# A change to a kernel

A Trainium2 kernel in raw Bass. Each change is traced through the code before it is run; then its result is given, and at the end why.

## The inputs

From the reference program:

~~~python
kernel_name = 'mk_gnn_resnorm_d4_gnn_r16_1fafc5'
~~~

The reference program's inputs, by name, type and shape:

~~~text
x: float32 [3125, 96]
src: int32 [53125]
dst: int32 [53125]
edge_attr_32: float32 [53125, 32]
L1_gnn_W1_msg: float32 [96, 96]
L1_gnn_W1_edge: float32 [32, 96]
L1_gnn_W1_root: float32 [96, 96]
L1_gnn_b1: float32 [96]
L1_gnn_W2_msg: float32 [96, 96]
L1_gnn_W2_edge: float32 [32, 96]
L1_gnn_W2_root: float32 [96, 96]
L1_gnn_b2: float32 [96]
L3_gnn_W1: float32 [96, 96]
L3_gnn_b1: float32 [96]
L3_gnn_gn_weight: float32 [96]
L3_gnn_gn_bias: float32 [96]
L3_gnn_gn_mean_scale: float32 [96]
L3_gnn_W2: float32 [96, 96]
L3_gnn_b2: float32 [96]
~~~

## The kernel

This version passes the check below. Parts that the changes do not touch are left out, as marked.

~~~python
import concourse.bass as bass
from concourse import mybir
from contextlib import ExitStack, contextmanager
F32 = mybir.dt.float32
F16 = mybir.dt.float16
BF16 = mybir.dt.bfloat16
I32 = mybir.dt.int32
ALU = mybir.AluOpType
ACT = mybir.ActivationFunctionType
X_AXIS = mybir.AxisListType.X
N, F, E = 3125, 96, 53125
P = 125
T = N // P
C = E // P
SRC_MID = N // 2
YS = 16.0
LO = 2048.0
NEG = -3.0e38
MAGIC = 1.5 * 2.0 ** 23
W = 5
S = P // W
NW = N // W
Q = 128
GN = -(-NW // Q)
WIN = 125
HOT = P + 1
# ... lines 27 to 29 left out
SPARE = 1800
# ... lines 31 to 34 left out
ATW = N + 3
BLK = 4
BANK = 512
G = 5
GE = G * P
HB = 5
EPS = 1e-5
ET = 128
NE_T = 416
EP = NE_T * ET
CH = 104
GT = 4
GW = GT * ET
IT = 16
N_IT = NE_T // IT
FROM_POOL = 11
CHUNKS = tuple(range(3 * h, 3 * h + 3) for h in range(7)) + (range(21, 25),)
NC = len(CHUNKS)
SLOTS = (0, 3, 6, 9)
RING = 13
# ... lines 55 to 60 stand in the diff
AE = 4 * 32
HP = 80
NPREP = 50
DEEP = 3
PREP = 32 * E // (HP * NPREP)
WHOLE = P // 16 * 16
class Chain:
    def __init__(self, eng, sem):
        self.eng, self.sem, self.n = eng, sem, 0
    def __call__(self, ins):
        self.n += 1
        ins.then_inc(self.sem, 1)
        self.eng.wait_ge(self.sem, self.n)
# ... lines 74 to 76 left out
    def sem(name):
        made.append(nc.alloc_semaphore(name=name))
        return made[-1]
# ... lines 80 to 82 left out
def build(nc, x, src, dst, src_cols, ea_t, w, out):
    top = ExitStack()
    with top:
        def keep(name, shape, dt):
            return top.enter_context(nc.sbuf_tensor(name, shape, dt))
        def sem(name):
            return top.enter_context(nc.semaphore(name))
        table = keep("counts", [128, T, ATW], F16)
        at = table[0:P, :, :]
        ident = keep("ident", [128, 128], F32)
        ident16 = keep("ident16", [128, 128], F16)
        dinv = keep("dinv", [P, T], F32)
        dinv_lo = keep("dinv_lo", [P, T], F32)
        dsqrt = keep("dsqrt", [P, T], F32)
        has_in = keep("has_in", [P, T], F32)
        end_idx = keep("end_idx", [128, T], I32)
        ends = keep("ends", [P, 3, T], F32)
        rows16 = keep("rows16", [128, T, 2 * F], F16)
        ev_d = nc.dram_tensor("edge_values", (2 * E + 2 * WIN, 3), F16).ap()
        start_d = nc.dram_tensor("window_starts", (1, GN * Q), I32).ap()
        mask_d = nc.dram_tensor("segment_mask", (1, EP), BF16).ap()
        src_d = nc.dram_tensor("sources", (1, EP), F16).ap()
        y_d = nc.dram_tensor("messages", (N, 2 * F), F16).ap()
        root_d = nc.dram_tensor("root_parked", (P, T, F), F32).ap()
        scan_d = nc.dram_tensor("running_max", (EP + 1, F), F32).ap()
        xs_d = nc.dram_tensor("state_parked", (P, T, F), F32).ap()
        ctx = dict(nc=nc, sem=sem, at=at, table=table, ident=ident, ident16=ident16, dinv=dinv, dinv_lo=dinv_lo, dsqrt=dsqrt,
                   has_in=has_in, end_idx=end_idx, ends=ends, start_d=start_d, ev_d=ev_d, mask_d=mask_d, src_d=src_d, y_d=y_d,
                   root_d=root_d, scan_d=scan_d, w=w, src_cols=src_cols)
        ctx["idx_all"] = keep("idx_all", [ET, NE_T], I32)
        ctx["ea_t"] = ea_t
        ctx["ea_d"] = nc.dram_tensor("attr_halves", (2, 32, E), F16).ap()
        ctx["deg"] = keep("deg", [P, T], F32)
        ctx["rows16"] = rows16
        y = rows16[0:P, :, :]
        rows = keep("conv_rows", [128, T, 2 * F], F16)
        ctx["conv_rows"] = rows
        xs = rows[:, :, :].bitcast(F32)[0:P, :, :]
        build_counts(ctx, src, dst, xs, x)
# ... lines 122 to 145 stand in the diff
def bc(ap, n):
    return ap.unsqueeze(2).to_broadcast([ap.shape[0], ap.shape[1], n])
def node_view(dram):
    return dram.rearrange("(t p) f -> p t f", p=P)
def build_counts(c, src, dst, xs, x):
    nc, at, table, ident, ident16 = c["nc"], c["at"], c["table"], c["ident"], c["ident16"]
    deg = c["deg"]
    with ExitStack() as st:
        sem = st.enter_context(phase_semaphores(nc))
        def sb(name, shape, dt=F32):
            return st.enter_context(nc.sbuf_tensor(f"b_{name}", shape, dt))
        def spare(k, cols, dt, rows=P, skip=0):
            wide = 1 if dt in (F16, BF16) else 2
            a = table[0:rows, k, SPARE + skip:SPARE + skip + wide * cols]
            return a if dt == F16 else a.bitcast(dt)
        low, hot = sb("low", [WIN, 2, S, 128], F16), sb("hot", [WIN, 2, S, HOT], F16)
# ... lines 162 to 164 left out
        lane = sb("lane", [128, 128], F16)
        row_no = sb("row_no", [128, 1])
        ident25 = sb("ident25", [128, 128], F16)
        minus = sb("minus", [1, 2, WIN], F16)
        base_of = sb("base_of", [128, GN * Q], F16)
        tri = sb("tri", [P, P])
        ones = sb("ones", [P, 2], F16)
# ... lines 172 to 181 left out
        below = spare(6, GN * Q, F16)
        neq, mask, src16 = spare(7, C, F32), spare(8, C, BF16), spare(9, C, F16)
        ev = spare(10, 3 * C, F16).rearrange("p (c a) -> p c a", a=3)
        rows = table[:, 11:11 + GN, SPARE:SPARE + 3 * WIN].rearrange("p g (e a) -> p g e a", a=3)
        dst_row = [spare(16 + g, C, I32, Q) for g in range(GN)]
        signs = [spare(16 + g, C, F16, Q, 2 * C) for g in range(GN)]
        by_tile = spare(21, GT * ET, I32, CH).rearrange("t (c p) -> t c p", p=ET)
        by_tile_f = spare(22, GT * ET, F32, CH).rearrange("t (c p) -> t c p", p=ET)
        pad = spare(23, PADS, F16)
        within = spare(5, GN * Q, F16)
        count = spare(6, NW, F32, 1)
        digit = at[:, 16:16 + GN, SPARE:SPARE + P * GN].rearrange("p g (n d) -> p g n d", d=W)
        win = sb("win", [WIN, 3], F16)
        off, off25, lo_key, hot_key = (sb(n, [WIN, 1]) for n in ("off", "off25", "lo_key", "hot_key"))
        low_f, hot_f = sb("low_f", [WIN, 128], F16), sb("hot_f", [WIN, P], F16)
        digit_f, tile_f = sb("digit_f", [WIN, 2 * P - W], F16), sb("tile_f", [WIN, 2 * T - 1], F16)
        loops, y, e, root = (keys_flat[:, k * 2 * T:(k + 1) * 2 * T].bitcast(F32) for k in range(4))
        ring = st.enter_context(nc.psum_tensor("count_ps", [128, RB, BANK], F32))
# ... lines 200 to 202 left out
        (s_dst, s_src, s_prev, s_x, s_cols, s_ev, s_mask, s_src16, s_stored, s_put, s_got) = (
            sem(f"b_{n}") for n in ("dst", "src", "prev", "x", "cols", "ev", "mask", "src16", "stored", "put", "got"))
        (s_pv, s_zero, s_ids, s_lane, s_ident, s_below, s_count, s_at_row, s_signs, s_begin, s_ch, s_pad) = (
            sem(f"b_{n}") for n in ("pv", "zero", "ids", "lane", "ident", "below", "count", "at_row", "signs", "begin", "ch", "pad"))
        s_row, s_win = ([sem(f"b_{n}{g}") for g in range(GN)] for n in ("row", "win"))
        (s_turned, s_keys, s_hot, s_pe, s_flush, s_digit, s_by_f, s_idx, s_idx_out, s_ceil, s_clear) = (
            sem(f"b_{n}") for n in ("turned", "keys", "hot", "pe", "flush", "digit", "by_f", "idx", "idx_out", "ceil", "clear"))
        s_padded, s_asked, s_srcf = (sem(f"b_{n}") for n in ("padded", "asked", "srcf"))
        (s_gate, s_step, s_load, s_hot2, s_bank2, s_added, s_tri, s_end, s_sq, s_root, s_edges, s_less) = (
            sem(f"b_{n}") for n in ("gate", "step", "load", "hot2", "bank2", "added", "tri", "end", "sq", "root", "edges", "less"))
# ... lines 213 to 229 left out
        with nc.Block() as block:
            @block.sync
            def _(sp):
                sp.dma_start(di[0:WHOLE, :], dst_v[0:WHOLE, :]).then_inc(s_dst, 16)
                sp.dma_start(si[WHOLE:P, :], src_v[WHOLE:P, :]).then_inc(s_src, 16)
                sp.wait_ge(s_zero, 1)
                for i in range(GT):
                    n = min(CH, E // ET - i * CH)
                    sp.dma_start(by_tile[0:n, i, :], src[i * CH * ET:(i * CH + n) * ET].rearrange("(t p) -> t p", p=ET)).then_inc(s_cols, 16)
                sp.dma_start(by_tile[E // ET % CH:E // ET % CH + 1, GT - 1, 0:E % ET],
                             src[E // ET * ET:E].rearrange("(o p) -> o p", o=1)).then_inc(s_cols, 16)
# ... lines 241 to 251 left out
                sp.dma_start(xs[:, :, :], node_view(x)).then_inc(s_x, 16)
# ... lines 253 to 314 left out
            def _(act):
                act.dma_start(di[WHOLE:P, :], dst_v[WHOLE:P, :]).then_inc(s_dst, 16)
                act.dma_start(si[0:WHOLE, :], src_v[0:WHOLE, :]).then_inc(s_src, 16)
# ... lines 318 to 334 left out
                for ps in (slice(0, WHOLE), slice(WHOLE, P)):
                    act.dma_start(ev_flat[0:3 * E].rearrange("(p c) -> p c", p=P)[ps, :],
                                  ev[ps, :, :].rearrange("p c a -> p (c a)")).then_inc(s_edges, 16)
# ... lines 338 to 352 left out
                act.activation(root, loops, ACT.Sqrt).then_inc(s_root, 1)
# ... lines 354 to 420 left out
            def _(v):
# ... lines 422 to 484 left out
                for t in range(T):
# ... lines 486 to 489 left out
                    ks = slice(t * S, (t + 1) * S)
                    for k, one_hot, width in ((0, low, 128), (1, hot, HOT)):
# ... lines 492 to 505 left out
                def on_window(r, t, j, n, m):
# ... lines 507 to 509 left out
                    to = at[:, :, bass.ds(n * W, W)]
                    v.tensor_tensor(to, to, ps_key[0:P, 0:P].rearrange("p (d t) -> p t d", t=T), ALU.add).then_inc(s_added, 1)
# ... lines 512 to 519 left out
                ch(v.reciprocal(y, root))
# ... lines 521 to 523 left out
                ch(v.tensor_tensor(c["dinv"][:, :], y, e, ALU.mult))
                v.tensor_scalar(c["dinv_lo"][:, :], c["dinv"][:, :], LO, None, ALU.mult)
                v.scalar_tensor_tensor(c["dsqrt"][:, :], loops, 1.0 / LO, c["dinv"][:, :], ALU.mult, ALU.mult)
# ... lines 527 to 530 left out
def hop_state(c, st, tag, teleports=True):
    nc = c["nc"]
    def sb(name, shape, dt):
        return st.enter_context(nc.sbuf_tensor(f"{tag}_{name}", shape, dt))
    u1 = c["conv_rows"] if teleports else sb("u1", [P, T, 2 * F], F16)
# ... lines 536 to 542 stand in the diff
    else:
        h.update(clo=sb("clo", [P, HB, F], F32))
    return h
class AttrHalves:
    def __init__(self, c, st, tag):
        def sb(name, dt):
            return st.enter_context(c["nc"].sbuf_tensor(f"{tag}_{name}", [HP, DEEP, PREP], dt))
        self.zeros = st.enter_context(c["nc"].sbuf_tensor(f"{tag}_zeros", [ET, GT * F], F32))
        self.s_zeros, self.s_cleared = c["sem"](f"{tag}_zeros"), c["sem"](f"{tag}_cleared")
        self.scan_v = c["scan_d"][0:EP, :].rearrange("(g p j) f -> g p (j f)", j=GT, p=ET)
        self.raw, self.hi, self.lo = sb("raw", F32), sb("hi", F16), sb("lo", F16)
        self.s_raw, self.s_put_hi, self.s_put_lo = (
            [c["sem"](f"{tag}_{n}{k}") for k in range(DEEP)] for n in ("raw", "put_hi", "put_lo"))
        self.s_hi, self.s_lo = c["sem"](f"{tag}_hi"), c["sem"](f"{tag}_lo")
        self.from_d = c["ea_t"].rearrange("r e -> (r e)").rearrange("(p c) -> p c", p=HP)
        self.to_d = [c["ea_d"][k, :, :].rearrange("r e -> (r e)").rearrange("(p c) -> p c", p=HP) for k in range(2)]
    def sync(self, sp):
# ... lines 560 to 563 left out
        for n in range(NPREP):
            at_n = slice(n * PREP, (n + 1) * PREP)
# ... lines 566 to 574 left out
    def stored(self, sp):
        sp.wait_ge(self.s_cleared, 16 * CLEARED)
        for k in range(DEEP):
            for s in (self.s_put_hi[k], self.s_put_lo[k]):
                sp.wait_ge(s, 16 * len(range(k, NPREP, DEEP)))
# ... lines 580 to 597 left out
class RowNorm:
    def __init__(self, c, st, tag, xs, sq, n=G):
        self.c, self.xs, self.n = c, xs, n
        nc = c["nc"]
        self.sq = sq
        self.mean, self.var, self.y, self.e = (
            st.enter_context(nc.sbuf_tensor(f"{tag}_{k}", [P, n], F32)) for k in ("mean", "var", "y", "e"))
        self.s_mid, self.s_sq, self.s_var, self.s_root = (c["sem"](f"{tag}_{k}") for k in ("mid", "sq", "var", "root"))
# ... lines 606 to 622 left out
    def scalar(self, act, g):
        act.wait_ge(self.s_mid, g + 1)
        act.activation(self.sq, self.xs[:, g * self.n:(g + 1) * self.n, :], ACT.Square).then_inc(self.s_sq, 1)
        act.wait_ge(self.s_var, g + 1)
        act.activation(self.y[:, :], self.var[:, :], ACT.Sqrt).then_inc(self.s_root, 1)
class TileNorm:
    def __init__(self, c, st, tag, xs, junk):
        self.xs, self.junk = xs, junk
        nc = c["nc"]
        self.total, self.less, self.sq = (st.enter_context(nc.sbuf_tensor(f"{tag}_{k}", [P, T], F32)) for k in ("total", "less", "sq"))
        self.var, self.y, self.e = (st.enter_context(nc.sbuf_tensor(f"{tag}_{k}", [P, G], F32)) for k in ("var", "y", "e"))
        self.s_x, self.s_sum, self.s_less, self.s_sq, self.s_var, self.s_root = (
            c["sem"](f"{tag}_{k}") for k in ("x", "sum", "less", "sq", "var", "root"))
    def total_of(self, act, t):
        act.wait_ge(self.s_x, t + 1)
        act.activation(self.junk[:, t, :], self.xs[:, t, :], ACT.Identity, accum_out=self.total[:, t:t + 1]).then_inc(self.s_sum, 1)
# ... lines 639 to 664 left out
def hops(c, tag, h, x0, keep, teleport, count, norm=None, bias=None, out=None, halves=None, later=False):
    nc, sem, at = c["nc"], c["sem"], c["at"]
    u, uf, clo, cf, cl = (h[n] for n in ("u", "uf", "clo", "cf", "cl"))
    xa = h["xa"] if teleport else None
    NG = T // G
    with ExitStack() as st:
        ps = st.enter_context(nc.psum_tensor(f"{tag}_ps", [128, HB, BANK], F32))
        s_ch, s_pre, s_prehi, s_cl, s_b = (sem(f"{tag}_{n}") for n in ("ch", "pre", "prehi", "cl", "b"))
# ... lines 673 to 680 left out
        with nc.Block() as block:
# ... lines 682 to 687 left out
            def _(sp):
# ... lines 689 to 692 left out
                if out is not None:
                    for g in range(NG):
                        sp.wait_ge(s_out, g + 1)
                        for ps in (slice(0, WHOLE), slice(WHOLE, P)):
                            sp.dma_start(out[ps, g * G:(g + 1) * G, :], norm[ps, g * G:(g + 1) * G, :]).then_inc(s_stored, 16)
                    if not later:
                        sp.wait_ge(s_stored, 32 * NG)
# ... lines 700 to 725 left out
            def _(act):
                for g in range(NG):
                    gs = slice(g * G, (g + 1) * G)
                    act.wait_ge(s_pre, g + 1)
                    act.activation(u[0][:, gs, 0:F], uf[:, gs, :], ACT.Copy, scale=1.0 / LO).then_inc(s_prehi, 1)
                if xa is not None:
                    act.activation(xa, uf[:, :, :], ACT.Copy, scale=teleport).then_inc(s_prehi, 1)
                act.wait_ge(s_cl, 1)
                def one(hop, t, n, last_hop):
# ... lines 735 to 737 left out
                    act.activation(clo[:, b, :], ps[0:P, b, F:2 * F], ACT.Copy, scale=cl[:, t:t + 1]).then_inc(s_clo, 1)
                    if not last_hop:
# ... lines 740 to 743 left out
                        act.activation(u[(hop + 1) % 2][:, t, 0:F], uf[:, t, :], ACT.Copy, scale=1.0 / LO).then_inc(s_hi, 1)
# ... lines 745 to 758 left out
            def _(v):
                ch = Chain(v, s_ch)
                dinv = c["dinv"]
# ... lines 762 to 770 left out
                ch(v.scalar_tensor_tensor(cf[:, :], dinv[:, :], LO * keep, dinv[:, :], ALU.mult, ALU.mult))
                v.tensor_scalar(cl[:, :], cf[:, :], 1.0 / LO, None, ALU.mult).then_inc(s_cl, 1)
                v.wait_ge(s_cl, 1)
                v.wait_ge(s_prehi, NG + 1 if xa is not None else NG)
                if bias:
                    v.wait_ge(s_b, 16)
                if bias:
                    for g in range(NG):
                        gs = slice(g * G, (g + 1) * G)
                        ch(v.tensor_tensor(norm[:, gs, :], norm[:, gs, :], b_sb[:, :].unsqueeze(1).to_broadcast([P, G, F]), ALU.add))
                def one(hop, t, n, last_hop):
                    b = t % HB
                    v.wait_ge(s_clo, n)
                    v.scalar_tensor_tensor(uf[:, t, :], ps[0:P, b, 0:F], cf[:, t:t + 1], clo[:, b, :],
                                           ALU.mult, ALU.add).then_inc(s_w, 1)
                    v.wait_ge(s_w, n + HB)
                    if xa is not None:
                        v.tensor_tensor(uf[:, t, :], uf[:, t, :], xa[:, t, :], ALU.add).then_inc(s_uf, 1)
                    if not last_hop:
                        v.wait_ge(s_hi, n)
                        v.scalar_tensor_tensor(u[(hop + 1) % 2][:, t, F:2 * F], u[(hop + 1) % 2][:, t, 0:F], -LO,
                                               uf[:, t, :], ALU.mult, ALU.add).then_inc(s_u, 1)
                        return
                    if xa is not None:
                        v.wait_ge(s_uf, n)
                    if rn is None:
                        v.tensor_scalar(uf[:, t, :], uf[:, t, :], c["dsqrt"][:, t:t + 1], None, ALU.mult)
                        return
                    v.scalar_tensor_tensor(norm[:, t, :], uf[:, t, :], c["dsqrt"][:, t:t + 1], norm[:, t, :],
# ... lines 800 to 807 left out
                if rn:
                    rn.mean_of(v, T - 1)
                    rn.var_of(v, NG - 1)
                    rn.finish(v, ch, NG - 1).then_inc(s_out, 1)
        return s_stored, 32 * NG
def node_product(c, tag, xs, w1, w2=None, bias=None, hs=None, first=None, y16=None, conv=None, parked=None, head=None):
    nc, sem, ident = c["nc"], c["sem"], c["ident"]
    graph_norm = first is not None
    m = 2 * F if w2 else F
    per = 2 if w2 else G
    turns = [range(i, min(i + BLK, T)) for i in range(0, T, BLK)]
    batches = [range(i, min(i + per, T)) for i in range(0, T, per)]
    with ExitStack() as st:
        def sb(name, shape, dt=F32):
            return st.enter_context(nc.sbuf_tensor(f"{tag}_{name}", shape, dt))
        wc = sb("w", [F, m])
        xt = sb("xt", [F, N]) if w2 else hs["wide"][0:F, :]
# ... lines 825 to 833 stand in the diff
        col = sb("col", [F, 12]) if graph_norm else None
        junk = hs["u"][0] if graph_norm else None
        pt = st.enter_context(nc.psum_tensor(f"{tag}_pt", [128, 3, BANK], F32))
        py = st.enter_context(nc.psum_tensor(f"{tag}_py", [128, 4, BANK], F32))
        s_w, s_t, s_c, s_y, s_hi, s_o, s_ch, s_n, s_m, s_a = (
            sem(f"{tag}_{n}") for n in ("w", "t", "c", "y", "hi", "o", "ch", "n", "m", "a"))
        n_w = 16 * (1 + 2 * bool(w2) + 5 * graph_norm)
        NT = len(turns)
        def of(r, width):
            b = r.start // per
            return py[0:P, b % 4, 0:len(r) * m].rearrange("p (t f) -> p t f", f=m)[:, :, width]
        def groups_before(b):
            return -(-min(T, (-(-batches[b].stop // BLK) + 1) * BLK) // G)
        cuts = CUTS
        with nc.Block() as block:
            @block.sync
            def _(sp):
                sp.dma_start(wc[0:F, 0:F], c["w"][w1]).then_inc(s_w, 16)
                if graph_norm:
                    with nc.allow_non_contiguous_dma(reason="vectors of F values, one to a partition"):
                        for i, name in enumerate(("gn_weight", "gn_bias", "gn_scale", bias)):
                            sp.dma_start(par[:, i:i + 1], c["w"][name].rearrange("(f o) -> f o", o=1)).then_inc(s_w, 16)
                    sp.dma_start(wa[:, :], c["w"][first]).then_inc(s_w, 16)
# ... lines 857 to 868 stand in the diff
                        for ps in (slice(0, WHOLE), slice(WHOLE, P)):
                            sp.dma_start(yv[ps, a:b, :], y[ps, a:b, :]).then_inc(head.s_y, 16)
                    if parked:
                        sp.wait_ge(*parked)
            @block.tensor
            def _(pe):
                def turn(i):
                    if i >= 3:
                        pe.wait_ge(s_c, i - 2)
                    if conv:
                        pe.wait_ge(conv.s_ready, -(-turns[i].stop // G))
                    for t in turns[i]:
                        last = pe.transpose(pt[0:F, i % 3, (t % BLK) * P:(t % BLK + 1) * P], xs[:, t, :], ident[0:P, 0:P])
# ... lines 882 to 914 left out
            def _(act):
# ... lines 916 to 938 left out
                    act.wait_ge(s_m, 4)
                    for r in turns:
                        piece = xt[0:F, r.start * P:r.stop * P]
                        act.activation(piece, piece, ACT.Relu, bias=col[:, 5:6], scale=col[:, 4:5]).then_inc(s_n, 1)
                elif not w2:
                    for i in range(NT):
                        copy(i)
                if w2:
                    def park(a, z):
                        act.wait_ge(s_o, -(-z // per))
                        for ps in (slice(0, WHOLE), slice(WHOLE, P)):
                            act.dma_start(c["root_d"][ps, a:z, :], root[ps, a:z, :]).then_inc(head.s_root, 16)
                    done, left = 0, list(zip(cuts, cuts[1:]))
                    for b, r in enumerate(batches):
# ... lines 953 to 958 left out
                        act.activation(y[:, r.start:r.stop, 0:F], of(r, slice(0, F)), ACT.Copy, scale=YS).then_inc(s_hi, 1)
# ... lines 960 to 964 left out
            def _(pool):
                if head:
                    head.gpsimd(pool)
                if conv:
                    conv.gpsimd(pool)
            @block.vector
            def _(v):
                ch = Chain(v, s_ch)
                if w2:
                    v.wait_ge(s_w, n_w)
                if graph_norm:
# ... lines 976 to 985 left out
                    ch(v.scalar_tensor_tensor(col[:, 0:1], total, -1.0 / N, par[:, 2:3], ALU.mult, ALU.mult))
                    ch(v.scalar_tensor_tensor(middle, total, 1.0 / N, shift, ALU.mult, ALU.add))
# ... lines 988 to 993 left out
                    v.scalar_tensor_tensor(square, square, 1.0 / N, more, ALU.mult, ALU.add).then_inc(s_m, 1)
# ... lines 995 to 999 left out
                group = 0
                for b, r in enumerate(batches):
# ... lines 1002 to 1012 left out
                    else:
                        v.wait_ge(s_y, NT + b + 1)
                        v.tensor_copy(y[:, r.start:r.stop, :], of(r, slice(0, F))).then_inc(s_o, 1)
class ConvHead:
    def __init__(self, c, st):
        def sb(name, shape, dt):
            return st.enter_context(c["nc"].sbuf_tensor(f"head_{name}", shape, dt))
        TE = (IT - FROM_POOL) * ET
        self.c, self.TE = c, TE
        self.we, self.lane = sb("we", [AE, F], F16), sb("lane", [P, 1], F32)
        self.srcs, self.off = sb("srcs", [128, TE], F16), sb("offset_srcs", [P, TE], F16)
    def begin(self, tag, w_edge):
        self.w_edge = w_edge
        self.s_w, self.s_wf, self.s_we, self.s_init, self.s_srcs, self.s_off, self.s_y, self.s_root = (
            self.c["sem"](f"{tag}_{n}") for n in ("w", "wf", "we", "init", "srcs", "off", "y", "root"))
    def load_srcs(self, sp, i, width):
        sp.wait_ge(self.s_off, i + 1)
        at_edge = (i * IT + FROM_POOL) * ET
# ... lines 1031 to 1035 left out
    def sync(self, sp, wf):
        for k in range(4):
            sp.dma_start(wf[32 * k:32 * k + 32, :], self.c["w"][self.w_edge]).then_inc(self.s_w, 16)
        self.load_srcs(sp, 0, self.TE)
# ... lines 1040 to 1054 left out
def edge_conv(c, tag, y, result, head, sem, ends=False):
    nc, ident, ident16, ea_d = c["nc"], c["ident"], c["ident16"], c["ea_d"]
    idx_all = c["idx_all"]
    TAKEN = IT - FROM_POOL
    TE = TAKEN * ET
    NB = -(-TAKEN // 2)
    last_it = N_IT - 1
    LEFT = E - (EP - GW)
    LEFT_TAKEN = E - (EP - TE)
    by_dma = [list(range(g * GT, min(g * GT + GT, FROM_POOL))) for g in range(-(-FROM_POOL // GT))]
    from_dma = [min(GT, max(0, FROM_POOL - g * GT)) for g in range(GT)]
    with ExitStack() as st:
        def sb(name, shape, dt):
            return st.enter_context(nc.sbuf_tensor(f"{tag}_{name}", shape, dt))
        rows = result.rows
        gat = rows[:, 0:2 * FROM_POOL, :].rearrange("p (k j) f -> p k j f", k=2)
# ... lines 1071 to 1077 stand in the diff
        mk = sb("mask", [F, AHEAD, GW], BF16)
        tak = sb("evacuated", [ET, 2, 2 * F], F16)
        need = sb("need", [1, T], I32)
        we, off = head.we, head.off
        msg = st.enter_context(nc.psum_tensor(f"{tag}_msg", [128, 2, BANK], F32))
        acc = st.enter_context(nc.psum_tensor(f"{tag}_taken", [128, ACCS, BANK], F32))
        tr = st.enter_context(nc.psum_tensor(f"{tag}_tr", [128, 2, BANK], F32))
        s_zero, s_msg, s_scan, s_tr, s_back, s_hot, s_took, s_pair, s_evac = (
            sem(f"{tag}_{n}") for n in ("zero", "msg", "scan", "tr", "back", "hot", "took", "pair", "evac"))
        s_off = head.s_off
        s_gat = [[sem(f"{tag}_gat{k}_{g}") for g in range(len(by_dma))] for k in range(2)]
        none = rows[0:1, 2 * FROM_POOL, :].bitcast(F32) if ends else None
# ... lines 1090 to 1095 stand in the diff
        with nc.Block(no_gpsimd_drain=True) as block:
            @block.sync
            def _(sp):
                def load_group(i, g, width):
                    n = i * GT + g
# ... lines 1101 to 1106 left out
                head.load_srcs(sp, 1, TE)
# ... lines 1108 to 1110 left out
                for i in range(N_IT):
                    if i == 2:
                        if ends:
                            sp.wait_ge(s_ends, 1)
                        sp.dma_start(need[:, :], c["deg"][P - 1:P, :].bitcast(I32)).then_inc(s_need, 16)
                    if i + 2 < N_IT:
# ... lines 1117 to 1122 stand in the diff
                    pool.sem_inc(s, GT)
                for s in s_st:
                    pool.sem_inc(s, 16)
                pool.wait_ge(head.s_y, N_STORED)
                def room(i, j):
# ... lines 1128 to 1130 left out
                    else:
                        pool.wait_ge(s_took, (i + 1) * (NC - 1) + 2 * step + late)
                for i in range(N_IT):
                    for g, tiles in enumerate(by_dma):
                        for j in tiles:
# ... lines 1136 to 1139 left out
                            pool.indirect_dma_start(
                                out=gat[:, i % 2, j, :], out_offset=None, in_=c["y_d"],
                                in_offset=bass.IndirectOffsetOnAxis(ap=idx_all[:, i * IT + j:i * IT + j + 1], axis=0),
# ... lines 1143 to 1147 left out
                for k in range(2):
                    for g, tiles in enumerate(by_dma):
                        early = [k * FROM_POOL + j for j in tiles if k * FROM_POOL + j < EARLY]
                        if early:
                            stored = pool.value_load(need[0:1, early[-1]:early[-1] + 1], min_val=32, max_val=16 * (N_IT * GT // 2 + 1))
                            pool.wait_ge(s_msg, (N_IT - 2 + k) * GT + g + 1 + GT)
                            pool.sem_inc(s_gate, 1)
                            for parity in range(2):
                                pool.wait_ge(s_st[parity], stored)
                                pool.sem_inc(s_gate, 1)
                            for t in early:
                                result.gather(pool, t)
            @block.tensor
            def _(pe):
                def messages(i, g):
# ... lines 1163 to 1169 left out
                    if from_dma[g] < GT:
                        pe.wait_ge(s_evac, NB * (i + 1))
                    for j in range(GT):
                        t = g * GT + j
                        to = msg[0:F, k, j * ET:(j + 1) * ET]
                        row = gat[:, i % 2, t, :] if t < FROM_POOL else taken_rows(t - FROM_POOL, 1)[:, 0, :]
# ... lines 1176 to 1178 left out
                def take(i, h):
                    pe.wait_ge(s_hot, i * NC + h + 1)
# ... lines 1181 to 1191 left out
                    else:
                        for b in range(NB):
                            if h == 0 and b == 0 and i >= 2:
                                pe.wait_ge(s_evac, NB * (i - 1))
                            if h == 0 and b > 0 and i >= 1:
                                pe.wait_ge(s_evac, NB * (i - 1) + b)
# ... lines 1198 to 1200 left out
                            if h == NC - 1:
                                last.then_inc(s_pair, 1)
                    if h < NC - 1:
                        last.then_inc(s_took, 1)
                def turn_back(i, g):
                    n = i * GT + g
                    pe.wait_ge(s_back, n + (GT - 1))
                    pe.wait_ge(s_scan, n + (GT + 1))
                    for j in range(GT):
                        last = pe.transpose(tr[0:ET, g % 2, j * F:(j + 1) * F], scanned[0:F, g % 2, j * ET:(j + 1) * ET], ident[0:F, 0:F])
                    last.then_inc(s_tr, 1)
                def takes(i, *chunks):
                    if i < N_IT:
# ... lines 1214 to 1216 left out
                takes(0, *range(NC))
                for i in range(N_IT):
# ... lines 1219 to 1233 left out
            def _(v):
                def one_hots(i, *chunks):
                    for h in chunks if i < N_IT else ():
                        v.wait_ge(s_off, i + 2)
                        if h >= len(SLOTS):
                            v.wait_ge(s_took, i * (NC - 1) + h - len(SLOTS) + 1)
                        elif i and h < len(SLOTS) - 1:
                            v.wait_ge(s_took, (i - 1) * (NC - 1) + h + len(SLOTS) + 1)
                        elif i:
                            v.wait_ge(s_pair, i * NB)
                        for k, t in enumerate(CHUNKS[h]):
                            last = v.tensor_scalar(hot[:, SLOTS[h % len(SLOTS)] + k, :], off[:, :], float(t * P - SRC_MID), None, ALU.is_equal)
                        last.then_inc(s_hot, 1)
                def scan(i, g):
                    n = i * GT + g
                    k = g % 2
                    v.wait_ge(s_mk[n % AHEAD], 16 * (n // AHEAD) + 16)
                    v.wait_ge(s_tr, n + (GT - 1))
                    v.wait_ge(s_scan, n + GT)
                    v.wait_ge(s_msg, n + (GT + 1))
                    v.tensor_tensor_scan(scanned[0:F, k, :], mk[:, n % AHEAD, :], msg[0:F, k, :],
# ... lines 1255 to 1263 stand in the diff
                if ends:
                    ch = Chain(v, s_ch)
                    ch(v.memset(c["end_idx"][:, :], 0))
                    end, low, tile = (c["ends"][:, k, :] for k in range(3))
                    ch(v.tensor_scalar(tile, end, (GW - 1) / 2.0, 1.0 / GW, ALU.subtract, ALU.mult))
# ... lines 1269 to 1274 left out
                    ch(v.tensor_scalar(tile, low, (ET - 1) / 2.0, 1.0 / ET, ALU.subtract, ALU.mult))
# ... lines 1276 to 1280 left out
                for i in range(N_IT):
                    scan(i, 0)
                    one_hots(i + 1, 4, 5)
                    scan(i, 1)
                    one_hots(i + 1, 6, 7)
                    scan(i, 2)
                    one_hots(i + 2, 0, 1)
                    scan(i, 3)
                    one_hots(i + 2, 2, 3)
            @block.scalar
            def _(act):
                def evacuate(i):
                    act.wait_ge(s_msg, i * GT + GT)
                    for b in range(NB):
                        n = min(2, TAKEN - 2 * b)
                        act.wait_ge(s_pair, NB * i + b + 1)
                        act.activation(taken_rows(2 * b, n),
                                       acc[:, (NB * i + b) % ACCS, 0:n * 2 * F].rearrange("p (j f) -> p j f", f=2 * F),
                                       ACT.Copy).then_inc(s_evac, 1)
                def send_back(i, g):
                    n = i * GT + g
                    act.wait_ge(s_st[g % 2], 32 * i + 16 * (g // 2) + 16)
                    act.wait_ge(s_tr, n + (GT + 1))
                    act.activation(back[:, g % 2, :], tr[0:ET, g % 2, 0:GT * F], ACT.Copy, scale=1.0 / YS).then_inc(s_back, 1)
                    act.wait_ge(s_back, n + (GT + 1))
                    act.dma_start(scan_v[n, :, :, :],
                                  back[:, g % 2, :].rearrange("p (j f) -> p j f", f=F)).then_inc(s_st[g % 2], 16)
                act.wait_ge(s_hot, NC)
# ... lines 1309 to 1313 left out
                for i in range(N_IT):
# ... lines 1315 to 1317 left out
                    if i + 2 < N_IT:
                        act.wait_ge(s_hot, (i + 2) * NC)
                        head.offset_srcs(act, i + 2)
                    send_back(i, 1)
                    if i < last_it:
# ... lines 1323 to 1333 stand in the diff
    def gather(self, pool, t):
        pool.indirect_dma_start(out=self.res[:, t, :], out_offset=None, in_=self.c["scan_d"],
# ... lines 1336 to 1343 stand in the diff
    def vector(self, v, ch, g):
        res, root = (a[0:P, g * G:(g + 1) * G, :] for a in (self.res, self.root))
        v.wait_ge(self.s_root[g], 32)
        v.wait_ge(self.s_maxima[g], 16 * G)
# ... lines 1348 to 1354 stand in the diff
    with ExitStack() as st:
# ... lines 1356 to 1363 stand in the diff
            return slice(g * G, (g + 1) * G)
        with nc.Block() as block:
            @block.gpsimd
            def _(pool):
                pool.sem_inc(s_w, HB)
# ... lines 1369 to 1380 stand in the diff
                    return pe.matmul(ps[:, t % HB, 0:2 * F], at[:, k, t * P:t * P + 128], u[hop % 2][:, k, :],
                                     start=(k == 0), stop=(k == T - 1), skip_group_check=True)
                for hop in range(count + 1):
                    by_group = HB if hop in (0, count) else 0
                    for g in range(NG if by_group else 0):
                        pe.wait_ge(s_u, hop * T + g * G + G)
                        for t in range(HB):
# ... lines 1388 to 1391 left out
                            if g == NG - 1:
# ... lines 1393 to 1397 left out
                                pe.wait_ge(s_u, hop * T + k + 1)
                            last = product(hop, t, k)
                        last.then_inc(s_pe, 1)
            @block.scalar
            def _(act):
                def high(g, n):
                    act.wait_ge(s_pre, n)
                    act.activation(u[0][:, group(g), 0:F], uf[:, group(g), :], ACT.Copy, scale=1.0 / LO).then_inc(s_prehi, 1)
                for g in range(NG):
                    rn.scalar(act, g)
                    if g:
                        high(g - 1, g)
                high(NG - 1, NG)
                act.activation(xa, uf[:, :, :], ACT.Copy, scale=teleport).then_inc(s_xa, 1)
                act.wait_ge(s_cl, 2)
                for hop in range(count + 1):
                    for t in range(T):
# ... lines 1415 to 1418 left out
                        act.activation(clo[:, b, :], ps[0:P, b, F:2 * F], ACT.Copy,
                                       scale=(cl if hop < count else cl_next)[:, t:t + 1]).then_inc(s_clo, 1)
                        if hop < count - 1:
                            act.wait_ge(s_uf, n)
                            act.activation(u[(hop + 1) % 2][:, t, 0:F], uf[:, t, :], ACT.Copy, scale=1.0 / LO).then_inc(s_hi, 1)
                        elif hop == count - 1:
# ... lines 1425 to 1430 left out
                            if t >= G + 3 and t % G == 3:
                                high(t // G - 1, NG + t // G)
                    if hop == count - 1:
# ... lines 1434 to 1436 left out
                        tn.root_of(act, NG - 1)
                        high(NG - 1, 2 * NG)
            @block.vector
            def _(v):
                ch = Chain(v, s_ch)
                dinv = c["dinv"]
                def scaled(g):
                    v.tensor_tensor(uf[:, group(g), :], norm[:, group(g), :], bc(c["dinv_lo"][:, group(g)], F), ALU.mult).then_inc(s_pre, 1)
                def low(g, n):
                    v.wait_ge(s_prehi, n)
                    v.scalar_tensor_tensor(u[0][:, group(g), F:2 * F], u[0][:, group(g), 0:F], -LO, uf[:, group(g), :],
                                           ALU.mult, ALU.add).then_inc(s_u, G)
                for to, low_to, by in ((cf, cl, keep), (cf_next, cl_next, 1.0)):
                    ch(v.scalar_tensor_tensor(to[:, :], dinv[:, :], LO * by, dinv[:, :], ALU.mult, ALU.mult))
                    v.tensor_scalar(low_to[:, :], to[:, :], 1.0 / LO, None, ALU.mult).then_inc(s_cl, 1)
                for g in range(NG + 1):
                    if g < NG:
                        conv.vector(v, ch, g)
# ... lines 1455 to 1461 stand in the diff
                        scaled(g - 1)
                    if g >= 2:
                        low(g - 2, g - 1)
                low(NG - 1, NG)
                v.wait_ge(s_cl, 2)
                for hop in range(count + 1):
                    for t in range(T):
# ... lines 1469 to 1471 left out
                        v.scalar_tensor_tensor(uf[:, t, :], ps[0:P, b, 0:F], (cf if hop < count else cf_next)[:, t:t + 1],
                                               clo[:, b, :], ALU.mult, ALU.add).then_inc(s_w, 1)
                        v.wait_ge(s_w, n + HB)
                        if hop == count:
                            v.tensor_scalar(uf[:, t, :], uf[:, t, :], c["dsqrt"][:, t:t + 1], None, ALU.mult)
                            continue
                        v.tensor_tensor(uf[:, t, :], uf[:, t, :], xa[:, t, :], ALU.add).then_inc(s_uf, 1)
                        if hop < count - 1:
                            v.wait_ge(s_hi, n)
                            v.scalar_tensor_tensor(u[(hop + 1) % 2][:, t, F:2 * F], u[(hop + 1) % 2][:, t, 0:F], -LO,
# ... lines 1482 to 1484 left out
                        v.scalar_tensor_tensor(norm[:, t, :], uf[:, t, :], c["dsqrt"][:, t:t + 1], norm[:, t, :],
# ... lines 1486 to 1493 left out
                        if t >= G + 3 and t % G == 3:
                            low(t // G - 1, NG + t // G)
                    if hop == count - 1:
                        tn.mean_of(v, T - 1)
                        tn.var_of(v, NG - 1)
                        ch(tn.finish(v, ch, NG - 1))
                        scaled(NG - 1)
                        low(NG - 1, 2 * NG)
# ... lines 1502 to 1526 left out
~~~

## The check

Each version is built for the chip and then run in the instruction-level simulator with its race detector on. The run must end, and the outputs must be finite and agree with the reference within bounds. A version can fail by a data race, a semaphore race, a deadlock, NaN or inf, wrong values, a read of memory that it has not written, or a refusal by the build. The simulator fills memory that was never written with NaN and refuses most reads of bytes that still belong to an earlier tile.

## Change 1, to the kernel above

~~~diff
--- before.py
+++ after.py
@@ -55,6 +55,8 @@
 ACCS = 4
 AHEAD = 3
 EARLY = 2 * FROM_POOL
+STATES_EARLY = 2
+BACK_AT = -(-4 * N // 32) * 32
 CUTS = (0, 6, 12, 18, 22, T)
 N_STORED = 32 * (len(CUTS) - 1)
 CLEARED = 16
@@ -122,24 +124,34 @@
         with ExitStack() as st:
             hs = hop_state(ctx, st, "l0", teleports=False)
             stored = hops(ctx, "l0", hs, xs, 1.0, 0.0, 2, norm=xs, out=xs_d, halves=AttrHalves(ctx, st, "l0a"), later=True)
+        convs_at = -(-nc.sbuf_base // 32) * 32
+        ctx["wide"] = nc.alloc_sbuf_tensor_at("l2_wide", [P, N], F32, offset=convs_at)
+        xs2 = nc.alloc_sbuf_tensor_at("x_state_back", [P, T, F], F32, offset=convs_at + BACK_AT)
         with ExitStack() as s1:
+            ring_hot = s1.enter_context(nc.sbuf_tensor("conv_hot", [P, RING, (IT - FROM_POOL) * ET], F16))
+            ctx["hot"] = ring_hot
+            ctx["root"] = nc.alloc_sbuf_tensor_at("conv_root", [P, T, F], F32, offset=convs_at + 2 * RING * (IT - FROM_POOL) * ET - 4 * T * F)
             head = ConvHead(ctx, s1)
             head.begin("c1h", "W1_edge")
             node_product(ctx, "c1w", xs, "W1_msg", "W1_root", "b1", y16=y, parked=stored, head=head)
             result = ConvResult(ctx, "c1r", rows)
             with phase_semaphores(nc) as phase_sem:
+                result.root = ctx["root"]
                 edge_conv(ctx, "c1", y, result, head, phase_sem, ends=True)
                 head.begin("c2h", "W2_edge")
                 with ExitStack() as st:
                     node_product(ctx, "c2w", result.res[0:P, :, :], "W2_msg", "W2_root", "b2", y16=y, conv=result, head=head)
             result = ConvResult(ctx, "c2r", rows)
             second = ExitStack()
+            result.root = ctx["wide"][:, 0:T * F].rearrange("p (t f) -> p t f", f=F)
+            result.state, result.parked, result.s_state = xs2, xs_d, [sem(f"c2r_state{g}") for g in range(T // G)]
             edge_conv(ctx, "c2", y, result, head, second.enter_context(phase_semaphores(nc)))
-        xs = keep("x_state_back", [P, T, F], F32)
+        xs = xs2
+        keep("wide_and_state", [128, BACK_AT // 4 + T * F], F32)
         with ExitStack() as st:
             hs = hop_state(ctx, st, "l2")
             h = hs["uf"]
-            sixteen_and_one(ctx, "l2", hs, result, xs, xs_d, 0.9, 0.1, 16)
+            sixteen_and_one(ctx, "l2", hs, result, xs, 0.9, 0.1, 16)
             second.close()
             node_product(ctx, "g2w", h, "g_W2", hs=hs, first="g_W1", bias="g_b1")
             hops(ctx, "g2", hs, h, 1.0, 0.0, 1, bias="g_b2", norm=xs, out=node_view(out))
@@ -536,7 +548,7 @@
     h = dict(u=[c["rows16"][0:P, :, :], u1[0:P, :, :]], uf=sb("uf", [P, T, F], F32),
              cf=sb("cf", [P, T], F32), cl=sb("cl", [P, T], F32))
     if teleports:
-        wide = sb("wide", [P, N], F32)
+        wide = c["wide"]
         h.update(cf_next=sb("cf_next", [P, T], F32), cl_next=sb("cl_next", [P, T], F32),
                  wide=wide, xa=wide[:, 0:T * F].rearrange("p (t f) -> p t f", f=F),
                  clo=wide[:, T * F:(T + HB) * F].rearrange("p (b f) -> p b f", f=F))
@@ -825,9 +837,7 @@
         y = y16 if w2 else hs["uf"]
         b_row = sb("b_row", [P, F]) if w2 else None
         wf = sb("edge_w", [AE, F]) if head else None
-        root = sb("root", [P, T, F]) if w2 else None
-        if conv:
-            conv.root = root
+        root = c["root"] if w2 else None
         wa = sb("wa", [F, F]) if graph_norm else None
         par = sb("par", [F, 4]) if graph_norm else None
         part = sb("part", [F, 2 * len(turns)]) if graph_norm else None
@@ -857,12 +867,7 @@
                 if w2:
                     sp.dma_start(wc[0:F, F:m], c["w"][w2]).then_inc(s_w, 16)
                     sp.dma_start(b_row[:, :], row_vector(c, bias, P)).then_inc(s_w, 16)
-                    if conv:
-                        conv.load_root(sp, 0)
                     head.sync(sp, wf)
-                    if conv:
-                        for g in range(1, T // G):
-                            conv.load_root(sp, g)
                     yv = node_view(c["y_d"])
                     for a, b in zip(cuts, cuts[1:]):
                         sp.wait_ge(s_o, -(-b // per))
@@ -1071,7 +1076,7 @@
         def taken_rows(j, n):
             k = (j // 2 * 2) % 4
             return tak[:, j - 2:j - 2 + n, :] if k else rows[:, 2 * FROM_POOL + j - j // 4 * 2:2 * FROM_POOL + j - j // 4 * 2 + n, :]
-        hot = sb("hot", [P, RING, TE], F16)
+        hot = c["hot"]
         scanned = sb("scanned", [F, 2, GW], F32)
         back = sb("back", [ET, 2, GT * F], F32)
         attr = sb("attr", [AE, AHEAD, GW], F16)
@@ -1090,6 +1095,7 @@
         s_none, s_ends, s_need, s_gate = (sem(f"{tag}_{n}") for n in ("none", "ends", "need", "gate"))
         s_ea, s_mk = ([sem(f"{tag}_{n}{k}") for k in range(AHEAD)] for n in ("ea", "mk"))
         s_st = [sem(f"{tag}_st{k}") for k in range(2)]
+        result.s_st = s_st
         s_ch = sem(f"{tag}_ch")
         scan_v = c["scan_d"][0:EP, :].rearrange("(g p j) f -> g p j f", j=GT, p=ET)
         halves_v = ea_d.rearrange("h r e -> (h r) e")
@@ -1117,6 +1123,8 @@
                         head.load_srcs(sp, i + 2, LEFT_TAKEN if i + 2 == last_it else TE)
                     for g in range(GT):
                         load_group(i, g, LEFT if i == last_it and g == GT - 1 else GW)
+                sp.wait_ge(s_pair, NB * N_IT)
+                result.early(sp)
             @block.gpsimd
             def _(pool):
                 for s in (s_msg, s_scan, s_tr, s_back):
@@ -1255,9 +1263,9 @@
                                          scanned[0:F, 1 - k, GW - 1:GW], ALU.add, ALU.max).then_inc(s_scan, 1)
                 if ends:
                     v.memset(none, 0.0).then_inc(s_none, 1)
-                one_hots(0, 0, 1, 2)
+                one_hots(0, 0)
                 v.wait_ge(head.s_root, N_STORED)
-                one_hots(0, *range(3, NC))
+                one_hots(0, *range(1, NC))
                 v.memset(scanned[0:F, 1, GW - 1:GW], 0.0).then_inc(s_zero, 1)
                 v.wait_ge(s_zero, 1)
                 one_hots(1, 0, 1, 2, 3)
@@ -1323,11 +1331,9 @@
                         evacuate(i + 1)
                     send_back(i, 2)
                 send_back(last_it, 3)
-                for k in range(2):
-                    act.wait_ge(s_st[k], 16 * 2 * N_IT + 16)
 class ConvResult:
     def __init__(self, c, tag, rows):
-        self.c, self.rows, self.res, self.root = c, rows, rows[:, :, :].bitcast(F32), None
+        self.c, self.rows, self.res, self.root, self.state = c, rows, rows[:, :, :].bitcast(F32), None, None
         self.s_maxima = [c["sem"](f"{tag}_maxima{g}") for g in range(T // G)]
         self.s_root = [c["sem"](f"{tag}_root{g}") for g in range(T // G)]
         self.s_ready = c["sem"](f"{tag}_ready")
@@ -1336,8 +1342,18 @@
                                 in_offset=bass.IndirectOffsetOnAxis(ap=self.c["end_idx"][:, t:t + 1], axis=0),
                                 ).then_inc(self.s_maxima[t // G], 16)
     def gpsimd(self, pool):
+        for s in self.s_st:
+            pool.wait_ge(s, 16 * 2 * N_IT + 16)
         for t in range(EARLY, T):
             self.gather(pool, t)
+    def load_state(self, sp, g):
+        for ps in (slice(0, WHOLE), slice(WHOLE, P)):
+            sp.dma_start(self.state[ps, g * G:(g + 1) * G, :], self.parked[ps, g * G:(g + 1) * G, :]).then_inc(self.s_state[g], 16)
+    def early(self, sp):
+        for g in range(T // G):
+            self.load_root(sp, g)
+            if self.state is not None and g < STATES_EARLY:
+                self.load_state(sp, g)
     def load_root(self, sp, g):
         for ps in (slice(0, WHOLE), slice(WHOLE, P)):
             sp.dma_start(self.root[ps, g * G:(g + 1) * G, :], self.c["root_d"][ps, g * G:(g + 1) * G, :]).then_inc(self.s_root[g], 16)
@@ -1348,7 +1364,7 @@
         ch(v.tensor_tensor(root, root, res, ALU.add))
         ch(v.scalar_tensor_tensor(res, root, 0.01, root, ALU.mult, ALU.max))
         v.sem_inc(self.s_ready, 1)
-def sixteen_and_one(c, tag, h, conv, norm, parked, keep, teleport, count):
+def sixteen_and_one(c, tag, h, conv, norm, keep, teleport, count):
     nc, sem, at = c["nc"], c["sem"], c["at"]
     u, uf, xa, clo, cf, cl, cf_next, cl_next = (h[n] for n in ("u", "uf", "xa", "clo", "cf", "cl", "cf_next", "cl_next"))
     NG = T // G
@@ -1356,8 +1372,6 @@
         ps = st.enter_context(nc.psum_tensor(f"{tag}_ps", [128, HB, BANK], F32))
         s_ch, s_pre, s_prehi, s_cl, s_xa = (sem(f"{tag}_{n}") for n in ("ch", "pre", "prehi", "cl", "xa"))
         s_pe, s_clo, s_w, s_uf, s_hi, s_u, s_next = (sem(f"{tag}_{n}") for n in ("pe", "clo", "w", "uf", "hi", "u", "next"))
-        s_back = [sem(f"{tag}_back{g}") for g in range(NG)]
-        conv.root = xa
         rn = RowNorm(c, st, f"{tag}_r", norm, clo)
         tn = TileNorm(c, st, f"{tag}_n", norm, xa)
         def group(g):
@@ -1369,12 +1383,8 @@
                 conv.gpsimd(pool)
             @block.sync
             def _(sp):
-                for g in range(NG):
-                    if g >= 2:
-                        sp.wait_ge(conv.s_maxima[g - 2], 16 * G)
-                    conv.load_root(sp, g)
-                    for rows in (slice(0, WHOLE), slice(WHOLE, P)):
-                        sp.dma_start(norm[rows, group(g), :], parked[rows, group(g), :]).then_inc(s_back[g], 16)
+                for g in range(STATES_EARLY, NG):
+                    conv.load_state(sp, g)
             @block.tensor
             def _(pe):
                 def product(hop, t, k):
@@ -1455,7 +1465,7 @@
                     if g:
                         rn.spread(v, ch, g - 1)
                     if g < NG:
-                        v.wait_ge(s_back[g], 32)
+                        v.wait_ge(conv.s_state[g], 32)
                         rn.centre(v, ch, g, conv.res[0:P, group(g), :])
                     if g:
                         ch(rn.scale(v, ch, g - 1))
~~~

### Trace

1. The hunks, in order.
- Constants: `STATES_EARLY = 2`; `BACK_AT = -(-4*N//32)*32` = 12512.
- `build`: fixed-offset SBUF tensors `l2_wide`, `x_state_back`, `conv_root`; `conv_hot` hoisted into `s1`; `result.root/state/parked/s_state` set; `keep("wide_and_state")` reserves bytes.
- `hop_state`: `wide` becomes `c["wide"]`.
- `node_product`: `root` becomes `c["root"]`; the `conv.load_root` calls leave.
- `edge_conv`: `hot = c["hot"]`; `result.s_st = s_st`; sync waits `s_pair >= NB*N_IT`, then `result.early`; `one_hots` split moved from chunk 3 to chunk 1; the final `act.wait_ge(s_st[k])` removed.
- `ConvResult`: `gpsimd` waits on `s_st`; new `load_state`, `early`.
- `sixteen_and_one`: `s_back` replaced by `conv.s_state`; sync loads states 2..4 only, without the `s_maxima` waits.

2. Byte map per partition, from `convs_at`. TE = 5·128 = 640, so `conv_hot` is 13·640·2 = 16640 bytes, 1280 a slot. `wide` covers 0..12500. `xs2` covers 12512..22112. `conv_root` starts at 16640 − 9600 = 7040 and ends at 16640. `xa`, the second `result.root`, covers 0..9600, and `clo` 9600..11520. `wide_and_state` is (3128 + 2400)·4 = 22112 bytes, equal to `xs2`'s end. These overlaps assume `conv_hot` lands at `convs_at`; it is the first allocation after `convs_at` is read. `root` now lies inside `hot`, and the later phase total moves by at most 12 bytes, so space is likely not at issue.

3. Do the early one-hot writes hit `root` while `park` still reads it? `root` starts at 7040/1280 = slot 5.5. Chunk 0 writes `SLOTS[0]+k`, slots 0..2, bytes 0..3840, clear of it. Chunk 1 writes slots 3..5, up to 7680, and overlaps. The change puts `v.wait_ge(head.s_root, N_STORED)` before chunk 1. `park` gives 5 cuts × 2 DMAs × 16 = 160, and N_STORED = 32·5 = 160. That is the full count, so all park reads are done.

4. Does `early` in c1 overwrite ring slots still being read? It loads `root_d` into bytes 7040..16640, slots 5..12. TAKEN = 5, NB = 3, N_IT = 26, so the wait is `s_pair >= 78`. `take` increments `s_pair` once per `b` when `h == NC-1`, 3 × 26 = 78, on the matmul itself. The Trainium skill, "TensorE: Matmul & The Clock Gate", states that matmuls complete in program order, so every earlier read of `hot` has ended. The last vector write, chunk 7 of i = 25, is covered by `pe.wait_ge(s_hot, i*NC+h+1)` = 208. `one_hots(26,…)` and `one_hots(27,…)` are empty.

5. Is `root_d` complete before `early` reads it? Chain: park DMAs → vector's wait on `head.s_root` 160 → `s_hot` increments → PE → `s_pair` 78 → sync. Each link is a semaphore wait, which settles it for both convs.

6. In `c2w`, `root` is both the loaded conv root and the new root output. `conv.vector` waits `s_root[g] >= 32`, then uses and rewrites group g. The batch loop writes new root tiles on the vector queue. PE's `turn` waits `conv.s_ready >= ceil(turns[i].stop/G)`, so batch b's product follows the conv work on the groups holding its tiles: batch 0 (tiles 0,1) needs group 0; batch 12 (tile 24) needs turn 6 and `s_ready >= 5`. The removed lines `conv.root = root` set up the same sharing, and only the load moved earlier. The write lines (1002–1012) are left out.

7. `early` in c2. Root loads go to bytes 0..9600, slots 0..7, behind the same `s_pair` wait. State group g occupies 12512 + 1920g: group 0 ends at 14432, group 1 at 16352 ≤ 16640, inside the ring. Group 2 would run to 18272, past the ring into `head.we`, `srcs`, `off`, and `STATES_EARLY = 2` stops there. Root and state ranges are disjoint (9600 < 12512). `xs_d` was completed under `sp.wait_ge(*parked)` in `c1w`, on the same sync queue.

8. States 2..4 are written by `sixteen_and_one`'s sync with no wait, bytes 16352..22112. These alias ring slot 12 and the head tensors: `we` 192 bytes, `lane`, `srcs` 1280, `off` 1280, ending near 19400, then `scanned` (4096 bytes). Are their accesses finished? `we`, `off`, `scanned` are accessed by engine instructions of the `edge_conv` block; `srcs` loads were consumed by `offset_srcs`. Ordering rests on the block end. The Trainium skill does not say what a block end does; the removed code loaded group 0 into the same reclaimed range at block start with no wait, so no new reliance appears in the printed lines.

9. The removed `act.wait_ge(s_st[k])`: up to two `back` → `scan_d` stores may be in flight at block end. Readers of `scan_d`: early gathers keep `pool.wait_ge(s_st[parity], stored)`; late gathers now wait 16·52 + 16 = 848. Per parity there are 52 stores plus the initial `pool.sem_inc(s, 16)`: 848, an exact match. The semaphores stay alive: c1's `phase_sem` encloses `c2w`, and `second.close()` follows `sixteen_and_one`.

10. Who overwrites `back` while those stores read it? `back` is freed with `edge_conv`'s stack. With `hot` hoisted, locals start near 19400: `scanned` to about 23500, `back` (3072 bytes) about 23500..26570.
- In `c2w`, allocation starts at the same 19400: `wc` 768 bytes, then `xt` 12500 bytes, about 20170..32670, covering `back`. `wc` falls in `scanned`. `b_row` and `wf` lie above `xt`.
- `back` maps to `xt` columns about 830..1600, tiles 6..12. Turn 1 (tiles 4..7) waits `s_ready >= 2`. Group 1's gathers, tiles 5..9, are early ones and wait only for `stored`, a data-dependent count below 848.
- The `xt` writer lines are left out; for `w2` no printed line shows the engine or its waits.

11. The same question after c2. `wide_and_state` ends at 22112; `hop_state` then allocates `uf`, 9600 bytes, 22112..31712 (`u1` is `conv_rows`). `back` lies at `uf` offsets about 1390..4460, tiles 3..11, groups 0..2. `scaled(0)` writes `uf[:, group(0), :]` on vector in trip g = 1. Its waits: `s_root[0..1]`, `s_maxima[0..1] >= 80`, `s_state`, and the `RowNorm` semaphores.
- `s_maxima[0]` and `[1]` come from tiles 0..9, all below EARLY = 22, issued inside `edge_conv`. Tiles 0..3 wait `s_msg >= 24·4+1+4` = 101 and `s_st >= stored`; tiles 8..10 wait 103 and their own `stored`. Edges are sorted by destination, so tile 9's segments end near 40 % of the stores, far below 848.
- `pool.wait_ge(s, 848)` precedes only gathers 22..24, group 4, which vector meets in trip g = 4, after `scaled(0)`, `scaled(1)`, `scaled(2)`.
- The last stores are `send_back(25, 2)` and `send_back(25, 3)`, reading `back[:, 0]` and `back[:, 1]`. No printed wait orders them before the `uf` writes.

12. Does the block end close this? The Trainium skill, "DMA: Bandwidth & Descriptors", states that only the full completion semaphore shows a DMA finished. The printed code treats block ends as not covering DMAs: `hops` with `later=True` returns `s_stored` for a later wait, and `early` relies on DMAs crossing the boundary. The final stores therefore stay unordered against writes to `xt` in `c2w` and `uf` in `sixteen_and_one`.

13. Remaining items. `s_state[g]` gets 32 each, matching `wait_ge(conv.s_state[g], 32)`. `xa` as `result.root` is a view of the same `wide` that `hop_state` reuses. `act.activation(xa, …)` follows `high(NG-1, NG)`, after all `conv.vector` groups. All new DMAs are plain fp32 copies from sync, legal. No wait is unreachable.

14. Weighing. The ring, root and state aliasing closes at steps 3, 4 and 7. The open item is the freed `back` buffer, read by in-flight stores while `xt`, then `uf`, is written. The addresses are estimated from the printed allocation order, and unprinted lines could add a wait. On the printed lines the expected first failure is a data race on those SBUF bytes, met in `c2w` or at `scaled(0)`.

Verdict before the run: it fails with a data race (chance of passing: 42 in 100).

### Result

The version failed with a data race.

~~~text
RaceCondition: Single-core race (core 0)
WRITE(c2w_xt) without proper synchronization with prior op READ(c1_back) that updates c1_st0 to 848, but this WRITE only waited on c1_st0 >= 832. The prior op is SDMA packets on HWDGE queue of Activation (qActDynamicHW) engines 0,1,2,3,4,5,6,7,8,9,10,11,12,13,14,15 (#117 on engine 0).
Prior Instruction I-14710 : ACT DMACopy wait:S[c1_back]>=107 out=[dt.float32@running_max_set+5013504:[[384, 128], [1, 384]]] in=[dt.float32@c1_back_set:[[768, 128], [1, 384]]] queue=qActDynamicHW mode=Copy oob_is_err=True cce_op=AluOpType.bypass single_packet=False ant_dge_precooked=True  update:S[c1_st0]+=16
Current Instruction I-14853 : ACT Activation wait:S[c2w_t]>=2 out=[dt.float32@c2w_xt_set+500:[[3125, 96], [1, 500]]] in=[dt.float32@c2w_pt_set+512:[[1536, 96], [1, 500]], 0, 1, 0] func=ActivationFunctionType.Copy  update:S[c2w_c]++1
~~~

## Trying a fix

Steps 10 and 12 found it: `c2w_xt` overwrites `c1_back` with only `c1_st0 >= 832` observed, one 16 short of 848. ACT must again wait for 848 on both parities before its block ends; this covers `xt` and `uf`, where `gpsimd` alone does not.

~~~diff
--- before.py
+++ after.py
@@ -1332,4 +1332,6 @@
                     send_back(i, 2)
                 send_back(last_it, 3)
+                for k in range(2):
+                    act.wait_ge(s_st[k], 16 * 2 * N_IT + 16)
 class ConvResult:
     def __init__(self, c, tag, rows):
~~~

Each parity receives 16 + 52 × 16 = 848, so the restored waits are reachable and cover every read of `back`. The kernel before the change relied on the same waits to order its late gathers across the block end. The early root and state loads stay. The remaining risk is a second race in the new aliases, for example the unwaited loads of states 2 to 4, which the first error could have hidden; the byte map makes that less likely. Chance of passing: 82 in 100.

The patched version passed the check.

The pass confirms that the restored ACT waits order the final stores before the `xt` writes. It does not show whether `uf` would have raced, and it was not run on a chip. The try's 52 stores a parity rest partly on left-out lines of ScalarE's loop; the message's 848 confirms them for `c1_st0`. The ACT waits also cover `uf`, which vector writes: `scaled(0)` follows the `RowNorm` semaphores, which ACT raises after those waits. The fault is cured with more order than needed, since the whole block end waits, giving up overlap of those stores with the next phase. "must again wait for 848" is too strong: waits on ACT before the first `xt` copy and on vector before `scaled(0)` are other places.

## Why change 1 failed

The deciding rule comes from the message: an engine's write to bytes that a DMA reads must be ordered behind that DMA's completion, here `c1_st0 >= 848`. Before the change, ScalarE's closing waits, taken before the block end, protected `back`. The block end alone does not order these stores of ScalarE's.

A chip is exposed too. Nothing ahead of the write shows that the store has finished reading `back`, as step 12 has it, so a late store could carry `xt` values into `running_max`.

The trace in hindsight. The verdict before the run was right. Step 10 decided it: `back` recounts to `xt` columns of about 832..1600, and turn 1 (500..999) overlaps `back[:, 0]`. Step 9's 848 holds. One clause of step 10 is false: the early gathers do not wait only for `stored`, they also wait on `s_msg`, as step 11 counts. Its "below 848" is not shown by the code either, since `max_val` is 16·(52 + 1) = 848.

The failing run settles three doubts: the `xt` writer is ScalarE, no unprinted wait gave that write the full count, and the block end does not cover the stores, which step 8 left open and step 12 inferred.

Steps 4 and 6 rested on left-out lines (the matmuls in `take`, the root writes). Steps 10 and 11 used estimated addresses. Step 11's "sorted by destination" and "near 40 %" were guesses about unprinted input.

To carry over. When a closing wait on a store's semaphore is taken from the end of a phase, even if the engine that reads the DRAM destination waits instead, check the store's SBUF source as well. Each engine that writes a later tensor on those freed bytes needs to be ordered behind the store's completion first, for example by its full count, the engine that issued the DMA included.
